# A change to a kernel

A Trainium2 kernel in raw Bass. Each change is traced through the code before it is run; then its result is given, and at the end why.

## The inputs

From the reference program:

~~~python
kernel_name = 'mk_decoder_postln_d1_seqx_r4_c6f8db'
~~~

The reference program's inputs, by name, type and shape:

~~~text
x: float32 [1, 2048, 256]
ctx_1024: float32 [1, 1601, 256]
L0_attn_Wq: float32 [256, 1024]
L0_attn_Wkv: float32 [256, 2048]
L0_attn_Wout: float32 [1024, 256]
L0_attn_b_out: float32 [256]
L0_attn_pos_emb: float32 [64, 64]
L0_xattn_Wq: float32 [256, 256]
L0_xattn_bq: float32 [256]
L0_xattn_Wk: float32 [256, 256]
L0_xattn_bk: float32 [256]
L0_xattn_Wv: float32 [256, 256]
L0_xattn_bv: float32 [256]
L0_xattn_Wo: float32 [256, 256]
L0_xattn_bo: float32 [256]
L0_ffn_U1: float32 [256, 64]
L0_ffn_V1: float32 [64, 1024]
L0_ffn_b1: float32 [1024]
L0_ffn_U2: float32 [1024, 64]
L0_ffn_V2: float32 [64, 256]
L0_ffn_b2: float32 [256]
~~~

## The kernel

This version passes the check below. Parts that the changes do not touch are left out, as marked.

~~~python
import concourse.bass as bass
from concourse import mybir
from contextlib import ExitStack
F32 = mybir.dt.float32
F32R = mybir.dt.float32r
I16 = mybir.dt.int16
I32 = mybir.dt.int32
ALU = mybir.AluOpType
ACT = mybir.ActivationFunctionType
AX = mybir.AxisListType
N, D = 2048, 256
H, C, T = 16, 64, 64
P = 128
NT = N // P
DC = D // P
BANK = 512
PAIRS = NT // 2
G = H * PAIRS
# ... lines 19 to 33 left out
LASTP = G - PAIRS
LASTV = G - NT
# ... lines 36 to 41 left out
def wait_apart(eng, sem, value, waited):
    eng.wait_ge(sem, value)
    eng.sem_inc(waited, 1)
# ... lines 45 to 51 left out
        self.last = [2, 3, 4, 5]
# ... lines 53 to 55 left out
    bank, i = ct // 4, ct % 4
# ... lines 57 to 63 left out
    return {"cx": take(MT, D), "Wk2": take(DC, D), "bk": take(1, DC)[:, 0, :]}
def load_early(eng, A, loaded):
    c, parts = A["ctx_1024"][0], early_parts(A)
    eng.dma_start(parts["cx"][:, 0:MT - 1, :],
                  c[0:(MT - 1) * P, :].rearrange("(t p) d -> p t d", p=P)).then_inc(loaded, 16)
    eng.dma_start(parts["cx"][0:MR, MT - 1, :], c[(MT - 1) * P:M, :]).then_inc(loaded, 16)
    eng.dma_start(parts["Wk2"], A["L0_xattn_Wk"].rearrange("(c p) n -> p c n", p=P)).then_inc(loaded, 16)
    for k in range(DC):
        eng.dma_start(parts["bk"][:, k:k + 1],
                      A["L0_xattn_bk"][k * P:(k + 1) * P].rearrange("(p a) -> p a", a=1)).then_inc(loaded, 16)
def attention(nc, A):
    x, Wq, Wkv, pos = A["x"], A["L0_attn_Wq"], A["L0_attn_Wkv"], A["L0_attn_pos_emb"]
    ident, attn, furthest_all, started, waited = A["ident"], A["attn"], A["furthest_all"], A["ident_ready"], A["waited"]
    with ExitStack() as ctx:
        def sb(name, shape, dt=F32):
            return ctx.enter_context(nc.sbuf_tensor(name, shape, dt))
        def pb(name, shape, dt=F32):
            return ctx.enter_context(nc.psum_tensor(name, shape, dt))
        def sem(name):
            return ctx.enter_context(nc.semaphore(name))
        xT = A["xT"]
        xv = sb("xv", [P, DC, P])
        wqk = sb("wqk", [P, DC, 3 * C])
        wv = sb("wv", [P, DC, 2 * C])
        qk = sb("qk", [P, 2, 2, QK])
        qk_scale = sb("qk_scale", [P, 2])
# ... lines 90 to 96 stand in the diff
        k_near = sb("k_near", [C, 2, W + T])
        q_now = sb("q_now", [P, 2 * P])
        probs = sb("probs", [P, 2, N])
        probsT = sb("probsT", [P, 2, NT, P])
        table = sb("table", [P, T])
        tanh = sb("tanh", [P, 2, W])
        passed = sb("passed", [P, 2, W])
        near_table_in = sb("near_table_in", [P, 2, W])
        behind = sb("behind", [P, 2, W])
        cut = sb("cut", [P, 2, W])
        rnd = sb("rnd", [P, 2, W])
        frac = cut
        dist = sb("dist", [P, 2, W], I16)
        even = sb("even", [P, 2, W], I16)
        mask = sb("mask", [P, BITS, 2, W], I16)
        z = sb("z", [P, 2, 2, W])
        prod = sb("prod", [P, 2, W])
        corr = prod
        zeros = sb("zeros", [P, W])
        bias_half = sb("bias_half", [P, 1])
        bias_rnd = sb("bias_rnd", [P, 1])
        bias_dist = sb("bias_dist", [P, 1])
        posx = cut[:, 0, 0:T]
        mx = sb("mx", [P, 2, 4])
        nbias = sb("nbias", [P, 2])
        rsum = sb("rsum", [P, 2])
        Sc = pb("Sc", [P, 4 * BANK])
        rings = pb("rings", [P, 2, BANK])
        ring = [rings[:, i, :] for i in range(2)]
        out = pb("out", [P, BANK])
        turns = pb("turns", [P, BANK])
        xs = probs[:, :, :].rearrange("p a (t d) -> p (a t) d", d=D)
        near_win = rings[:, :, 0:W]
        near_E = rings[:, :, W:W + T]
        x_in = [sem(f"x_in{j}") for j in range(NT // 4)]
        pos_in = sem("pos_in")
        w_in = sem("w_in")
        xv_in = sem("xv_in")
        far_in = sem("far_in")
        now_in = sem("now_in")
        consts = sem("consts")
        dve_consts = sem("dve_consts")
        compared = sem("compared")
        tabled = sem("tabled")
        slot_full = sem("slot_full")
        slot_out = sem("slot_out")
        near_full = sem("near_full")
        near_out = sem("near_out")
        bank_full = sem("bank_full")
        exp_done = sem("exp_done")
        out_full = sem("out_full")
        v_in = sem("v_in")
# ... lines 149 to 154 stand in the diff
        bias_ready = sem("bias_ready")
        rsum_done = sem("rsum_done")
        scanned = sem("scanned")
        shifted = sem("shifted")
        step_in = sem("step_in")
        rounded = sem("rounded")
        dist_in = sem("dist_in")
        z_in = sem("z_in")
        prod_done = sem("prod_done")
        corr_done = sem("corr_done")
        block = ctx.enter_context(nc.Block())
        UNIT = 3
        def queries(h, odd, block, unit=None):
            half = slice(0, C) if odd else slice(C, P)
            if unit is None:
                return qk[half, h % 2, int(odd), bass.ds(block // 2 * STEP, STEP)]
            return qk[half, h % 2, int(odd), bass.ds(block // 2 * STEP + unit * P, P)]
        SCANS = ["scan 0", "scan 1"]
        SC = len(SCANS)
        CHAIN = ["mask 6", "even", "mask 5", "shift 6", "mask 4", "shift 5", "mask 3", "shift 4", "mask 2",
                 "shift 3", "fractions", "shift 2", "mask 1", "mask 0", "shift 1", "slopes", "last shift"]
        CH = len(CHAIN)
        @block.sync
        def _(sp):
            for j in range(NT // 4):
# ... lines 180 to 182 left out
            for half in range(2):
                sp.dma_start(cut[half * C:(half + 1) * C, 0, 0:T], pos[:, :]).then_inc(pos_in, 16)
            def load_far(g, odd):
                h, t = g // PAIRS, g % PAIRS
                for i in range(2):
                    rows = slice(0, C) if i else slice(C, P)
                    sp.dma_start(q_far[rows, :], queries(h, odd, t, i)).then_inc(far_in, 16)
            def load_near(h):
                sp.dma_start(k_near[:, h % 2, 0:W], qk[C:P, h % 2, 1, HALF - W:HALF]).then_inc(k_near_in, 16)
            def load_now(g, odd):
                h, t = g // PAIRS, g % PAIRS
                sp.dma_start(q_now[0:C, :], queries(h, odd, t)).then_inc(now_in, 16)
                sp.dma_start(q_now[C:P, :], queries(h, odd, t)).then_inc(now_in, 16)
            def weights(h, values=True):
                for part in range(2):
                    sp.dma_start(wqk[:, :, part * 2 * C:part * 2 * C + C],
                                 Wq[:, bass.ds(h * C, C)].rearrange("(c p) n -> p c n", p=P)).then_inc(w_in, 16)
                sp.dma_start(wqk[:, :, C:2 * C],
                             Wkv[:, bass.ds(h * C, C)].rearrange("(c p) n -> p c n", p=P)).then_inc(w_in, 16)
                if values:
                    sp.dma_start(wv[:, :, :],
                                 Wkv[:, bass.ds((h + 1) // 2 * 2 * C + H * C, 2 * C)]
                                 .rearrange("(c p) n -> p c n", p=P)).then_inc(w_in, 16)
            def load_tile(g):
                sp.dma_start(xv[:, :, :], xT[:, :, bass.ds((g % NT) * P, P)]).then_inc(xv_in, 16)
# ... lines 208 to 223 left out
            def body(g, odd, late=False, first=False, tile=True, far=True, head=False, near=False):
                base = slots_before(g, late)
                if far:
                    wait_apart(sp, near_full, g + 2, waited)
                    wait_apart(sp, slot_out, 8 + 2 * PAIRS if first else base - 4, waited)
                    load_far(g + 2, odd)
# ... lines 230 to 233 left out
                load_now(g + 1, not odd)
# ... lines 235 to 242 left out
            body(0, False, first=True)
# ... lines 244 to 247 left out
            weights(2)
            with sp.Fori(1, LASTV // PAIRS - 1) as h:
                body(h * PAIRS, False, head=True)
                body(h * PAIRS + 1, True, near=True)
                with sp.Fori(2, PAIRS, 2) as t:
                    body(h * PAIRS + t, False)
                    body(h * PAIRS + t + 1, True)
                weights(h + 2)
            body(LASTV - PAIRS, False, head=True)
            body(LASTV - PAIRS + 1, True, near=True)
            with sp.Fori(LASTV - PAIRS + 2, LASTV, 2) as g:
                body(g, False)
                body(g + 1, True)
            weights(H - 1, values=False)
            body(LASTV, False, tile=False, head=True)
            body(LASTV + 1, True, tile=False, near=True)
            with sp.Fori(LASTV + 2, LASTP, 2) as g:
                body(g, False, tile=False)
                body(g + 1, True, tile=False)
            sp.wait_ge(slot_full, slots_before(LASTP - 1, False) + Slots().values + 1)
            load_early(sp, A, A["ctx_in"])
            body(LASTP, False, late=True, tile=False, head=True)
            body(LASTP + 1, True, late=True, tile=False)
            with sp.Fori(LASTP + 2, G - 2, 2) as g:
                body(g, False, late=True, tile=False)
                body(g + 1, True, late=True, tile=False)
# ... lines 274 to 288 stand in the diff
                pool.wait_ge(near_out, c * 2 + 2)
                if not (isinstance(c, int) and c == 0):
                    wait_apart(pool, corr_done, c, waited)
                nc.gpsimd.tensor_copy(z[:, 0, :, :], near_table_in[:, :, :]).then_inc(z_in, 1)
            def products(c):
                pool.wait_ge(shifted, c * CH + CH)
                nc.gpsimd.tensor_tensor(prod[:, :, 1:W], frac[:, :, 1:W], z[:, 1, :, 1:W],
                                        ALU.mult).then_inc(prod_done, 1)
            def corrections(c):
                wait_apart(pool, prod_done, c + 1, waited)
                nc.gpsimd.tensor_tensor(corr[:, :, 1:W], prod[:, :, 1:W], z[:, 0, :, 1:W],
                                        ALU.add).then_inc(corr_done, 1)
            def furthest(c):
                wait_apart(pool, scanned, c * SC + SC, waited)
                nc.gpsimd.tensor_copy(furthest_all[:, bass.ds(c * 2, 2)], behind[:, :, 0]).then_inc(compared, 1)
            pool.wait_ge(dve_consts, 5)
            furthest(0)
            start_table(0)
            products(0)
            corrections(0)
            furthest(1)
            with pool.Fori(1, G - 1) as c:
                start_table(c)
                products(c)
                corrections(c)
                furthest(c + 1)
            start_table(G - 1)
            products(G - 1)
            corrections(G - 1)
        @block.scalar
        def _(act):
            for s in range(8):
# ... lines 321 to 327 stand in the diff
                act.wait_ge(slot_full, base + k + 1)
                nc.scalar.activation(qk[:, h % 2, int(odd), bass.ds(b // 2 * STEP, STEP)], ring[k % 2][:, 0:STEP],
                                     ACT.Copy, scale=qk_scale[:, int(odd):int(odd) + 1])\
                    .then_inc(slot_out, 2 if alone else 1)
            def first_values(s, base):
                act.wait_ge(slot_full, base + 2)
                nc.scalar.activation(V[:, 0:2, bass.ds(s * 2, 2), 0:C].rearrange("p e t c -> p t e c"),
                                     ring[1][:, 0:4 * C].rearrange("p (t e c) -> p t e c", c=C, e=2),
                                     ACT.Copy).then_inc(slot_out, 1)
            def values(g, base, k):
                act.wait_ge(slot_full, base + k + 1)
                nc.scalar.activation(V[:, bass.ds((g // NT + 1) % 2 * 2, 2), g % NT, 0:C],
                                     ring[k % 2][:, 0:2 * C].rearrange("p (e c) -> p e c", c=C),
                                     ACT.Copy).then_inc(slot_out, 1)
            def near_tanh(c):
                act.wait_ge(near_full, c + 1)
                nc.scalar.activation(tanh[:, :, :],
                                     near_win, ACT.Tanh, scale=-0.5).then_inc(near_out, 1)
            def steps(c):
                act.wait_ge(near_out, c * 2 + 1)
                nc.scalar.activation(passed[:, :, :], tanh[:, :, :], ACT.Identity,
                                     scale=0.5, bias=bias_half[:, :]).then_inc(step_in, 1)
            def positions(c):
                act.wait_ge(scanned, c * SC + SC)
                nc.scalar.activation(rnd[:, :, :], behind[:, :, :], ACT.Identity, scale=TO_STEPS,
                                     bias=bias_rnd[:, :]).then_inc(rounded, 1)
# ... lines 354 to 357 left out
            def near_table(c, first=False):
                if not first:
                    wait_apart(act, z_in, c, waited)
                nc.scalar.activation(near_table_in[:, :, W - T:W], near_E, ACT.Copy).then_inc(near_out, 1)
            for s in range(PAIRS):
                project(s, s % 2 == 0, 8 + s * 2, 0)
                first_values(s, 8 + s * 2)
                if s == WINDOW0:
                    near_tanh(0)
                    near_table(0, first=True)
                    steps(0)
                    positions(0)
                    distances(0)
                if s == WINDOW1:
                    near_tanh(1)
                    near_table(1)
                    steps(1)
            def transposed(u, base, slots, sets=range(4)):
                for s in sets:
                    k = slots[s]
                    act.wait_ge(slot_full, base + k + 1)
                    nc.scalar.activation(probsT[:, u, 4 * s:4 * s + 4, :],
                                         ring[k % 2][:, :].rearrange("p (t q) -> p t q", q=P),
                                         ACT.Copy).then_inc(slot_out, 1)
            def scale(g, u):
                h, t = g // PAIRS, g % PAIRS
# ... lines 384 to 390 stand in the diff
                nc.scalar.activation(halves[:, :, :], out[:, 0:2 * P].rearrange("p (u q) -> p u q", q=P),
                                     ACT.Copy).then_inc(halves_out, 1)
            def exp_half(g, u, half):
                if half == 0:
                    act.wait_ge(bias_ready, g * 2 + u + 1)
                cols = slice(half * 2 * BANK, (half + 1) * 2 * BANK)
                nc.scalar.activation(probs[:, u, cols], Sc[:, cols], ACT.Exp, bias=nbias[:, u:u + 1],
                                     accum_out=sums[:, u, half:half + 1]).then_inc(exp_done, 1)
            def body(g, odd, late=False, first=False, second=False, proj=True, val=True, far=True, near=True):
                base = slots_before(g, late)
                at = Slots()
                if near:
                    positions(g + 1)
                    distances(g + 1)
                if not first:
                    transposed(0, base, at.late, (2, 3))
                    transposed(1, base, at.last)
                exp_half(g, 0, 0)
                exp_half(g, 0, 1)
                if not first and not second:
                    scale(g - 2, 0)
                    scale(g - 2, 1)
                if far:
                    near_tanh(g + 2)
                    near_table(g + 2)
# ... lines 416 to 419 left out
                if not first:
                    empty_halves(g - 1)
                if proj:
                    project(g + PAIRS, not odd, base, at.qk, alone=not val)
                if val:
                    values(g, base, at.values)
            body(0, False, first=True)
            body(1, True, second=True)
# ... lines 428 to 433 left out
            with act.Fori(LASTP, G - 2, 2) as g:
                body(g, False, late=True, proj=False, val=False)
                body(g + 1, True, late=True, proj=False, val=False)
            body(G - 2, False, late=True, proj=False, val=False, far=False)
            body(G - 1, True, late=True, proj=False, val=False, far=False, near=False)
            base, at = slots_before(G, True), Slots()
            transposed(0, base, at.late, (2, 3))
            transposed(1, base, at.last)
            scale(G - 2, 0)
            scale(G - 2, 1)
            empty_halves(G - 1)
            scale(G - 1, 0)
            scale(G - 1, 1)
        @block.tensor
        def _(pe):
            pe.wait_ge(started, 2)
            for s in range(8):
# ... lines 451 to 453 left out
                for j in range(4):
                    last = nc.tensor.transpose(ring[s % 2][:, j * P:(j + 1) * P],
                                               xs[:, s // 2 * 4 + j, s % 2 * P:(s % 2 + 1) * P],
                                               ident[:, :])
                last.then_inc(slot_full, 1)
            def project(s, odd, base, k, weights_at, alone=False):
                b = (s + 7) % PAIRS
                pe.wait_ge(w_in, weights_at)
                pe.wait_ge(slot_out, base + k - 1)
                at = 0 if odd else C
                for c in range(DC):
                    last = nc.tensor.matmul(ring[k % 2][:, 0:STEP], wqk[:, c, at:at + 2 * C],
                                            xT[:, c, bass.ds(b * STEP, STEP)],
                                            start=c == 0, stop=c == DC - 1)
                last.then_inc(slot_full, 2 if alone else 1)
            def project_values(s, base, k, ahead=False):
                if not ahead:
                    pe.wait_ge(xv_in, (s - PAIRS) * 16 + 16)
                pe.wait_ge(slot_out, base + k - 1)
                for i in range(2 if ahead else 1):
                    for c in range(DC):
                        tile = xT[:, c, (2 * s + i) * P:(2 * s + i + 1) * P] if ahead else xv[:, c, :]
                        last = nc.tensor.matmul(ring[k % 2][:, i * 2 * C:(i + 1) * 2 * C],
                                                tile, wv[:, c, :],
                                                start=c == 0, stop=c == DC - 1)
                last.then_inc(slot_full, 1)
            def window(c, par):
                pe.wait_ge(far_in, c * 32 + 32)
                for i in range(2):
                    rows = slice(0, C) if i else slice(C, P)
                    keys = k_near[:, par, :] if i else qk[C:P, par, 1, HALF - W:QK]
# ... lines 485 to 491 stand in the diff
                    pe.wait_ge(near_out, 2 if s == WINDOW0 + 1 else 4)
                project(s, s % 2 == 0, 8 + s * 2, 0, 64)
                project_values(s, 8 + s * 2, 1, ahead=True)
                if s == WINDOW0:
                    pe.wait_ge(tabled, 2)
                    pe.wait_ge(k_near_in, 16)
                    pe.wait_ge(slot_out, 8 + 2 * s + 2)
                    window(0, 0)
                if s == WINDOW1:
                    pe.wait_ge(slot_out, 8 + 2 * s + 2)
                    window(1, 0)
            def logits(par, u, half):
                cols = slice(half * BANK, (half + 1) * BANK)
                for r in range(2):
                    rows = slice(r * C, (r + 1) * C)
                    bank = half * 2 + r
                    last = nc.tensor.matmul(Sc[:, bank * BANK:(bank + 1) * BANK], q_now[rows, u * P:(u + 1) * P],
                                            qk[rows, par, r, cols], start=True, stop=True)
                last.then_inc(bank_full, 1)
            def transposes(u, base, slots, s):
                k = slots[s]
                pe.wait_ge(slot_out, base + k - 1)
                for j in range(4):
                    last = nc.tensor.transpose(ring[k % 2][:, j * P:(j + 1) * P],
                                               probs[:, u, (4 * s + j) * P:(4 * s + j + 1) * P], ident[:, :])
                last.then_inc(slot_full, 1)
            def outputs(g, base, slots, tiles, empty=True):
                if tiles[0] == 0:
                    if empty:
                        pe.wait_ge(halves_out, g)
                    wait_apart(pe, v_in, g // PAIRS * 16 + 16, waited)
                for t in tiles:
                    if t % 4 == 0:
                        pe.wait_ge(slot_out, base + slots[t // 4] + 1)
                    half = t % 2 * C
                    last = nc.tensor.matmul(out[half:half + C, 0:2 * P], V_now[:, token_tile(t), :],
                                            probsT[:, :, t, :], start=t < 2, stop=t >= NT - 2)
                if tiles[-1] == NT - 1:
                    last.then_inc(out_full, 1)
# ... lines 531 to 538 stand in the diff
                base = slots_before(g, late)
                at = Slots()
                pe.wait_ge(now_in, g * 32 + 32)
                if first:
                    pe.wait_ge(slot_out, 8 + 2 * PAIRS)
                if not first:
                    wait_apart(pe, exp_done, g * 4 - 1, waited)
                logits(par, 0, 0)
                if not first:
                    wait_apart(pe, exp_done, g * 4, waited)
                if new_keys:
                    wait_apart(pe, slot_out, base - 1, waited)
                logits(par, 0, 1)
                if not first:
                    transposes(0, base, at.late, 2)
                    transposes(0, base, at.late, 3)
                    transposes(1, base, at.last, 0)
                    transposes(1, base, at.last, 1)
                    if not second:
                        turns_of(g - 2)
                    transposes(1, base, at.last, 2)
                    transposes(1, base, at.last, 3)
                    outputs(g - 1, base, at.last, range(EARLY_TILES), empty=not second)
                if far:
                    wait_apart(pe, slot_out, base + at.now[0], waited)
                    window(g + 2, par if far_par is None else far_par)
# ... lines 565 to 572 left out
                if not first:
                    outputs(g - 1, base, at.last, range(EARLY_TILES, NT))
                if proj:
                    weights_at = (g // PAIRS) * 64 + 128 if val else H * 64 - 16
                    project(g + PAIRS, not odd, base, at.qk, weights_at, alone=not val)
# ... lines 578 to 580 left out
                if start == 0:
                    body(at, False, par, new_keys=True, **kw)
                    body(at + 1, True, par, **kw)
                with pe.Fori(2, PAIRS - 2, 2) as t:
                    body(at + t, False, par, **kw)
                    body(at + t + 1, True, par, **kw)
                if "late" in kw:
                    return
                body(at + PAIRS - 2, False, par, far_par=1 - par, **kw)
                body(at + PAIRS - 1, True, par, far_par=1 - par, **kw)
            body(0, False, 0, first=True)
            body(1, True, 0, second=True)
            head(0, 0, start=2)
            for h in range(1, H - 2):
                head(h * PAIRS, h % 2)
            head(LASTV, 0, val=False)
            head(LASTP, 1, late=True, proj=False, val=False)
            body(G - 2, False, 1, late=True, proj=False, val=False, far=False)
            body(G - 1, True, 1, late=True, proj=False, val=False, far=False)
            base, at = slots_before(G, True), Slots()
            pe.wait_ge(exp_done, 4 * G)
            transposes(0, base, at.late, 2)
            transposes(0, base, at.late, 3)
            transposes(1, base, at.last, 0)
            transposes(1, base, at.last, 1)
            turns_of(G - 2)
            transposes(1, base, at.last, 2)
            transposes(1, base, at.last, 3)
            outputs(G - 1, base, at.last, range(NT))
            pe.wait_ge(scaled, 2 * (G - 1))
            turns_of(G - 1)
        @block.vector
        def _(dve):
            nc.vector.memset(zeros[:, :], 0.0).then_inc(dve_consts, 1)
            nc.vector.memset(bias_half[:, :], 0.5).then_inc(dve_consts, 1)
            nc.vector.memset(bias_rnd[:, :], RND).then_inc(dve_consts, 1)
            nc.vector.memset(bias_dist[:, :], -2.0 * RND).then_inc(dve_consts, 1)
            nc.vector.memset(z[:, :, :, :], 0.0).then_inc(dve_consts, 1)
            dve.wait_ge(dve_consts, 5)
            dve.wait_ge(pos_in, 32)
            nc.vector.tensor_scalar(table[:, :], posx[:, ::-1], cut[:, 0, T - 1:T], float(C) ** 0.5,
                                    ALU.subtract, ALU.mult).then_inc(tabled, 1)
            dve.wait_ge(tabled, 1)
            for par in range(2):
                nc.vector.tensor_copy(k_near[:, par, W:W + T], table[0:C, :])
                last = nc.vector.tensor_copy(qk[C:P, par, 1, HALF:QK], table[C:P, :])
            last.then_inc(tabled, 1)
            def after_scan(c, step):
                wait_apart(dve, scanned, c * SC + (SCANS.index(step) + 1), waited)
            def after(c, step):
                wait_apart(dve, shifted, c * CH + (CHAIN.index(step) + 1), waited)
            def scan_positions(c):
                dve.wait_ge(step_in, c + 1)
                if not (isinstance(c, int) and c == 0):
                    wait_apart(dve, compared, c, waited)
                for i in range(2):
                    nc.vector.tensor_tensor_scan(behind[:, i, ::-1], passed[:, i, ::-1], zeros[:, :], -0.5,
                                                 ALU.add, ALU.add).then_inc(scanned, 1)
            def mask_of(c, b):
# ... lines 640 to 644 left out
            def fractions(c):
                after(c, "even")
                nc.vector.scalar_tensor_tensor(frac[:, :, :], even[:, :, :], -0.5, behind[:, :, :],
                                               ALU.mult, ALU.add).then_inc(shifted, 1)
# ... lines 649 to 673 left out
                mask_of(c, 3)
                shift(c, 4)
                mask_of(c, 2)
                shift(c, 3)
                fractions(c)
                shift(c, 2)
                mask_of(c, 1)
                mask_of(c, 0)
            def half_max(g, u, half):
                dve.wait_ge(bank_full, g * 4 + (u * 2 + half + 1))
                cols = slice(HALF, TAIL + 1) if half else slice(0, HALF)
                nc.vector.tensor_reduce(mx[:, u, half:half + 1], Sc[:, cols], AX.X, ALU.max).then_inc(dve_unit, 1)
            def window(g, u):
                wait_apart(dve, corr_done, g + 1, waited)
                nc.vector.tensor_tensor_reduce(Sc[:, TAIL + 1:N], Sc[:, TAIL + 1:N], corr[:, u, 1:W], 1.0, -3.0e38,
                                               ALU.add, ALU.max, mx[:, u, 2:3]).then_inc(dve_unit, 1)
            def bias(g, u):
                dve.wait_ge(dve_unit, g * 2 * UNIT + (u * UNIT + UNIT))
                nc.vector.tensor_reduce(nbias[:, u:u + 1], mx[:, u, 0:3], AX.X, ALU.max,
                                        negate=True).then_inc(bias_ready, 1)
            def add_halves(g):
                dve.wait_ge(exp_done, g * 4 + 4)
                nc.vector.tensor_reduce(rowsum[:, :], sums[:, :, :], AX.X, ALU.add).then_inc(summed, 1)
            def invert(g, used=True):
                wait_apart(dve, summed, g + 1, waited)
# ... lines 699 to 704 stand in the diff
                if not first:
                    add_halves(g - 1)
                half_max(g, 0, 1)
                window(g, 0)
# ... lines 709 to 714 stand in the diff
                bias(g, 1)
                if chain:
                    shift(c, 1)
                if not first:
                    invert(g - 1, used=not second)
                if scan:
                    scan_positions(c + 1)
                if chain:
                    slopes(c)
                    last_shift(c)
            scan_positions(0)
            first_shifts(0)
            shift(0, 1)
            slopes(0)
            last_shift(0)
            scan_positions(1)
            body(0, first=True)
            body(1, second=True)
            with dve.Fori(2, LASTP) as g:
                body(g)
            with dve.Fori(LASTP, G - 2) as g:
# ... lines 736 to 744 stand in the diff
    with ExitStack() as ctx:
        def sb(name, shape, dt=F32):
            return ctx.enter_context(nc.sbuf_tensor("all_" + name, shape, dt))
        def pb(name, shape, dt=F32):
            return ctx.enter_context(nc.psum_tensor("all_" + name, shape, dt))
        def sem(name):
            return ctx.enter_context(nc.semaphore("all_" + name))
        satrow = sb("satrow", [P, 1])
        satone = sb("satone", [1, 1])
        flag = sb("flag", [1, 1], I32)
        xT = sb("xT", [P, DC, N])
        xv = sb("xv", [P, DC, 2 * P])
        wq = sb("wq", [P, DC, C])
        wk = sb("wk", [P, DC, C])
        wv = sb("wv", [P, DC, C])
        qT = sb("qT", [C, N])
        kT = sb("kT", [C, N])
        V = sb("V", [P, NT, VW])
        q_now = sb("q_now", [C, P])
        posx = sb("posx", [C, T])
        table = sb("table", [C, T])
        etab = sb("etab", [P, T])
        slope = sb("slope", [P, T])
        probs = sb("probs", [P, N])
        rem = sb("rem", [P, N])
# ... lines 770 to 774 left out
        rsum = sb("rsum", [P, 1])
# ... lines 776 to 787 left out
        consts = sem("consts")
# ... lines 789 to 812 left out
        def _(sp):
            with sp.If(needed(sp) > 0):
# ... lines 815 to 822 left out
                with sp.Fori(0, H) as h:
                    wait_apart(sp, slot_full, h * HEAD + X_SLOTS, waited)
                    for dst, src, lo in ((wq, Wq, 0), (wk, Wkv, 0), (wv, Wkv, H * C)):
                        sp.dma_start(dst[:, :, :], src[:, bass.ds(h * C + lo, C)]
# ... lines 827 to 831 left out
        def _(act):
            with act.If(needed(act) > 0):
                def empty(n, par, dst, src, **kw):
                    act.wait_ge(slot_full, n + 1)
                    nc.scalar.activation(dst, src, ACT.Copy, **kw).then_inc(slot_out, 1)
                act.wait_ge(consts, 2)
                for s in range(X_SLOTS):
                    half, c = s // 4, s % 4 // 2
                    at = half * N // 2 + s % 2 * BANK
                    empty(s, s % 2, xT[:, c, at:at + BANK], ring[s % 2][:, :])
                with act.Fori(0, H) as h:
# ... lines 843 to 851 left out
                    with act.Fori(0, NT) as t:
                        u = h * NT + t
                        act.wait_ge(slot_out, h * HEAD + t * 4 + (X_SLOTS + PROJ))
                        nc.scalar.activation(q_now[:, :], qT[:, bass.ds(t * P, P)], ACT.Copy).then_inc(q_ready, 1)
                        act.wait_ge(logits_full, u + 1)
                        nc.scalar.activation(probs[:, :], Sc[:, :], ACT.Tanh, scale=0.5).then_inc(tanh_done, 1)
                        nc.scalar.activation(etab[:, :], tab[:, 0:T], ACT.Copy).then_inc(etab_done, 1)
# ... lines 859 to 865 left out
        def _(pe):
            pe.wait_ge(sat_done, 1)
            nc.tensor.transpose(out[0:1, 0:P], satrow[:, 0:1], ident[:, :]).then_inc(sat_turned, 1)
            with pe.If(needed(pe) > 0):
                for s in range(X_SLOTS):
                    half, c = s // 4, s % 4 // 2
                    pe.wait_ge(x_in, 16 * half + 16)
                    if s >= 2:
                        pe.wait_ge(slot_out, s - 1)
                    for j in range(4):
                        lo = (s % 2 * 4 + j) * D + c * P
                        last = nc.tensor.transpose(ring[s % 2][:, j * P:(j + 1) * P], xs[:, lo:lo + P], ident[:, :])
                    last.then_inc(slot_full, 1)
                pe.wait_ge(slot_out, X_SLOTS)
                pe.wait_ge(consts, 4)
                with pe.Fori(0, H) as h:
# ... lines 882 to 900 left out
                    with pe.Fori(0, NT) as t:
# ... lines 902 to 909 left out
                        for s in range(4):
                            wait_apart(pe, slot_out, h * HEAD + t * 4 + (X_SLOTS + PROJ + s - 1), waited)
                            for j in range(4):
                                lo = (4 * s + j) * P
                                last = nc.tensor.transpose(ring[s % 2][:, j * P:(j + 1) * P], probs[:, lo:lo + P],
                                                           ident[:, :])
# ... lines 916 to 922 left out
        def _(pool):
            with pool.If(needed(pool) > 0):
                nc.gpsimd.memset(V[:, :, C:VW], 1.0).then_inc(consts, 1)
        @block.vector
        def _(dve):
# ... lines 928 to 932 left out
            with dve.If(needed(dve) > 0):
                nc.vector.memset(ones[:, :], 1.0).then_inc(consts, 1)
                dve.wait_ge(pos_in, 16)
                nc.vector.tensor_scalar(table[:, :], posx[:, :][:, ::-1], posx[:, T - 1:T], float(C) ** 0.5,
                                        ALU.subtract, ALU.mult).then_inc(consts, 1)
                nc.vector.memset(slope[:, :], 0.0).then_inc(consts, 1)
                dve.wait_ge(consts, 4)
                def after(u, n):
                    wait_apart(dve, stepped, u * STEPS + n, waited)
                with dve.Fori(0, H) as h:
                    with dve.Fori(0, NT) as t:
                        u = h * NT + t
                        wait_apart(dve, tanh_done, u + 1, waited)
                        nc.vector.tensor_tensor_scan(rem[:, ::-1], probs[:, ::-1], ones[:, :], 0.0,
                                                     ALU.add, ALU.add).then_inc(stepped, 1)
# ... lines 948 to 954 left out
                        nc.vector.tensor_scalar(slope[:, 1:T], slope[:, 1:T], 0.5, None, ALU.mult)\
                            .then_inc(stepped, 1)
                        nc.vector.tensor_scalar(enc[:, :], rem[:, :], 0.0, etab[:, T - 1:T],
                                                ALU.mult, ALU.add).then_inc(stepped, 1)
                        after(u, 5)
                        with dve.Fori(0, T - 1) as p:
# ... lines 961 to 964 left out
                            nc.vector.scalar_tensor_tensor(enc[:, :], piece[:, :], slope[:, bass.ds(T - 1 - p, 1)],
                                                           enc[:, :], ALU.mult, ALU.add)
                            nc.vector.tensor_scalar(rem[:, :], rem[:, :], -2.0, None, ALU.add).then_inc(pieced, 1)
                            wait_apart(dve, pieced, at + 2, piece_waited)
                        nc.vector.tensor_tensor(enc[:, :], Sc[:, :], enc[:, :], ALU.add).then_inc(stepped, 1)
# ... lines 970 to 973 left out
                        nc.vector.reciprocal(rsum[:, :], out[:, C:VW]).then_inc(rsum_done, 1)
                        wait_apart(dve, rsum_done, u + 1, waited)
                        nc.vector.tensor_scalar(attn[:, t, bass.ds(h * C, C)], out[:, 0:C], rsum[:, 0:1],
                                                None, ALU.mult).then_inc(out_read, 1)
def cross_and_ffn(nc, A, out):
    with ExitStack() as ctx:
        def sb(name, shape, dt=F32):
            return ctx.enter_context(nc.sbuf_tensor(name, shape, dt))
        def pb(name, shape, dt=F32):
            return ctx.enter_context(nc.psum_tensor(name, shape, dt))
        def sem(name):
            return ctx.enter_context(nc.semaphore(name))
        ident, attn, started, waited = A["ident"], A["attn"], A["ident_ready"], A["waited"]
# ... lines 987 to 1037 left out
        half = sb("half", [P, 1])
# ... lines 1039 to 1099 left out
        def _(sp):
# ... lines 1101 to 1117 left out
            def load(t):
                sp.dma_start(at[:, :], attn[:, t, :]).then_inc(at_in, 16)
                sp.dma_start(xin[:, :], A["x"][0, bass.ds(t * P, P), :]).then_inc(xin_in, 16)
            def store(t):
                wait_apart(sp, res_done, t + 1, waited)
                sp.dma_start(out[0, bass.ds(t * P, P), :], res[:, :]).then_inc(stored, 16)
# ... lines 1124 to 1139 left out
        def _(pool):
            nc.gpsimd.memset(half[:, :], -0.5).then_inc(const2, 1)
# ... lines 1142 to 1146 left out
            nc.gpsimd.tensor_tensor(bo[:, :], bo[:, :], bvo[:, :], ALU.add).then_inc(const2, 1)
            pool.wait_ge(const2, 3)
            def inverse_deviation(k, norm):
                wait_apart(pool, var_done, k + 1, waited)
                nc.gpsimd.tensor_scalar(ve[:, norm:norm + 1], mv[:, norm, 1:2], EPS, 1.0,
                                        ALU.add, ALU.mult).then_inc(eps_done, 1)
                pool.wait_ge(eps_done, k + 1)
                nc.gpsimd.tensor_tensor(rstd[:, norm:norm + 1], ve[:, norm:norm + 1], half[:, :],
                                        ALU.pow).then_inc(rstd_done, 1)
            def input_residual(t):
# ... lines 1157 to 1160 left out
                nc.gpsimd.tensor_tensor(xb[:, :], xin[:, :], b_out[:, :], ALU.add).then_inc(xb_done, 1)
            def body(t, X=True, Z=True):
                s = numbered(NORM, ("X" if X else "") + ("Z" if Z else ""))
                base = at_iteration(NORM, t, 0)
                if Z:
                    inverse_deviation(base + s["x2"], 1)
                    pool.wait_ge(x2_done, t)
                    nc.gpsimd.tensor_tensor(x2b[:, :], x2[:, :], b2[:, :], ALU.add).then_inc(x2b_done, 1)
                if X:
# ... lines 1170 to 1172 left out
                    nc.gpsimd.tensor_tensor(x1b[:, (t + 1) % 2, :], x1[:, :], bo[:, :], ALU.add)\
# ... lines 1174 to 1184 left out
            nc.gpsimd.tensor_tensor(x2b[:, :], x2[:, :], b2[:, :], ALU.add).then_inc(x2b_done, 1)
            inverse_deviation(base + 1, 2)
        @block.scalar
        def _(act):
            act.wait_ge(const2, 2)
            act.wait_ge(ctx_in, EARLY * 16)
            def empty(n, dst, src, func=ACT.Copy, par=None, **kw):
# ... lines 1192 to 1212 left out
            def body(t, stages):
                s = numbered(ORDER, stages)
                base = at_iteration(ORDER, t, CTX_SLOTS) if stages != "Z" else end_of(ORDER, CTX_SLOTS)
                def out_of(name, dst, src, func=ACT.Copy, **kw):
# ... lines 1217 to 1261 left out
        def _(pe):
# ... lines 1263 to 1266 left out
            for c in range(DC):
                for b, (lo, w) in enumerate(MB):
                    if n >= 2:
                        pe.wait_ge(slot_out, n - 1)
                    for j in range((w + P - 1) // P):
                        rows = min(P, w - j * P)
                        last = nc.tensor.transpose(ring[n % 2][:, j * P:j * P + rows],
                                                   cx[0:rows, 4 * b + j, c * P:(c + 1) * P], ident[0:rows, 0:rows])
# ... lines 1275 to 1287 left out
            for e in range(DC):
                for c in range(DC):
                    last = nc.tensor.transpose(ring[n % 2][:, e * D + c * P:e * D + (c + 1) * P],
                                               Wv2[:, c, e * P:(e + 1) * P], ident[:, :])
            done(last)
            pe.wait_ge(slot_out, n)
            for e in range(DC):
                last = nc.tensor.transpose(ring[(n + 1) % 2][:, e * P:(e + 1) * P], bv[:, e * P:(e + 1) * P],
                                           ident[:, :])
# ... lines 1297 to 1321 left out
            def body(t, stages):
# ... lines 1323 to 1335 left out
                def two_transposes(name, src):
                    r = slot(name)
                    for c in range(DC):
                        last = nc.tensor.transpose(r[:, c * P:(c + 1) * P], src[:, c * P:(c + 1) * P], ident[:, :])
# ... lines 1340 to 1346 left out
                def four_transposes(name, src, first, count=4, last_rows=P):
                    r = slot(name)
                    for j in range(count):
                        lo = (first + j) * P
                        w = last_rows if j == count - 1 else P
                        last = nc.tensor.transpose(r[0:w, j * P:(j + 1) * P], src[:, lo:lo + w], ident[:, :])
# ... lines 1353 to 1448 left out
        def _(dve):
            def summed_up(mk, y, residual):
                dve.wait_ge(misc_full, mk + 1)
                nc.vector.tensor_tensor(y[:, :], misc[:, 0:D], residual, ALU.add).then_inc(misc_read, 1)
# ... lines 1453 to 1457 left out
            def scaled(k, which, y, dst, signal):
                dve.wait_ge(rstd_done, k + 1)
                nc.vector.tensor_scalar(dst[:, :], y[:, :], mv[:, which, 0:1], rstd[:, which:which + 1],
                                        ALU.subtract, ALU.mult).then_inc(signal, 1)
            def body(t, stages):
# ... lines 1463 to 1474 left out
                if Z:
                    scaled(base + s["x2"], 1, y2, x2, x2_done)
# ... lines 1477 to 1483 left out
                if X:
# ... lines 1485 to 1489 left out
                    scaled(base + s["x1"], 0, y1, x1, x1_done)
                if Y:
# ... lines 1492 to 1495 left out
                    nc.vector.scalar_tensor_tensor(y2[:, :], acc[:, 0:D], rs[:, 0:1], x1b[:, t % 2, :],
                                                   ALU.mult, ALU.add).then_inc(y2_done, 1)
                if Z:
# ... lines 1499 to 1503 left out
                    scaled(base + s["x3"], 2, y3, res, res_done)
# ... lines 1505 to 1515 left out
def layer(nc, A, out):
    ctx = ExitStack()
    with ctx:
        def sb(name, shape, dt=F32):
            return ctx.enter_context(nc.sbuf_tensor(name, shape, dt))
        A["attn"] = sb("attn", [P, NT, H * C])
        A["xT"] = sb("xT", [P, DC, N])
        A["ctx_in"] = ctx.enter_context(nc.semaphore("ctx_in"))
        A["ident"] = ident = sb("ident", [P, P])
        A["furthest_all"] = sb("furthest_all", [P, 2 * G])
        A["waited"] = ctx.enter_context(nc.semaphore("waited"))
        A["ident_ready"] = ident_ready = ctx.enter_context(nc.semaphore("ident_ready"))
        with nc.Block() as block:
            @block.gpsimd
            def _(pool):
                nc.gpsimd.memset(ident[:, :], 0.0).then_inc(ident_ready, 1)
                pool.wait_ge(ident_ready, 1)
                nc.gpsimd.affine_select(out=ident[:, :], in_=ident[:, :], compare_op=ALU.not_equal, fill=1.0,
                                        base=0, pattern=[[-1, P]], channel_multiplier=1).then_inc(ident_ready, 1)
# ... lines 1535 to 1555 left out
~~~

## The check

Each version is built for the chip and then run in the instruction-level simulator with its race detector on. The run must end, and the outputs must be finite and agree with the reference within bounds. A version can fail by a data race, a semaphore race, a deadlock, NaN or inf, wrong values, a read of memory that it has not written, or a refusal by the build. The simulator fills memory that was never written with NaN and refuses most reads of bytes that still belong to an earlier tile.

## Change 1, to the kernel above

~~~diff
--- before.py
+++ after.py
@@ -90,7 +90,6 @@
         V = sb("V", [P, 4, NT, C])
         V_now = sb("V_now", [P, NT, C])
         halves = sb("halves", [P, 2, P])
-        fold = sb("fold", [P, C])
         sums = sb("sums", [P, 2, 2])
         rowsum = sb("rowsum", [P, 2])
         q_far = sb("q_far", [P, P])
@@ -149,6 +148,7 @@
         halves_out = sem("halves_out")
         k_near_in = sem("k_near_in")
         turned = sem("turned")
+        added = sem("added")
         scaled = sem("scaled")
         summed = sem("summed")
         dve_unit = sem("dve_unit")
@@ -274,15 +274,10 @@
             body(G - 2, False, late=True, tile=False, far=False)
         @block.gpsimd
         def _(pool):
-            nc.gpsimd.memset(fold[:, :], 0.0).then_inc(consts, 1)
             nc.gpsimd.memset(near_table_in[:, :, :], 0.0).then_inc(consts, 1)
-            for half in range(2):
-                pool.wait_ge(consts, 2 + half)
-                nc.gpsimd.affine_select(out=fold[:, :], in_=fold[:, :], compare_op=ALU.not_equal, fill=1.0,
-                                        base=-half * C, pattern=[[-1, C]], channel_multiplier=1).then_inc(consts, 1)
-            pool.wait_ge(consts, 4)
             for odd in range(2):
                 of_q, of_k = (slice(0, C), slice(C, P)) if odd else (slice(C, P), slice(0, C))
+                pool.wait_ge(consts, 1 + 2 * odd)
                 nc.gpsimd.memset(qk_scale[of_q, odd:odd + 1], C ** -0.5).then_inc(consts, 1)
                 nc.gpsimd.memset(qk_scale[of_k, odd:odd + 1], 1.0).then_inc(consts, 1)
             def start_table(c):
@@ -321,7 +316,7 @@
                 act.wait_ge(slot_full, s + 1)
                 nc.scalar.activation(xT[:, s % 2, s // 2 * BANK:(s // 2 + 1) * BANK], ring[s % 2][:, :],
                                      ACT.Copy).then_inc(slot_out, 1)
-            act.wait_ge(consts, 8)
+            act.wait_ge(consts, 5)
             act.wait_ge(dve_consts, 5)
             def project(s, odd, base, k, alone=False):
                 h, b = s // PAIRS, (s + 7) % PAIRS
@@ -384,7 +379,7 @@
                 if u == 0:
                     act.wait_ge(rsum_done, g + 1)
                     wait_apart(act, turned, g + 1, waited)
-                nc.scalar.activation(attn[:, t * 2 + u, bass.ds(h * C, C)], turns[:, u * C:(u + 1) * C], ACT.Copy,
+                nc.scalar.activation(attn[:, t * 2 + u, bass.ds(h * C, C)], turns[:, u * P:u * P + C], ACT.Copy,
                                      scale=rsum[:, u:u + 1]).then_inc(scaled, 1)
             def empty_halves(g):
                 act.wait_ge(out_full, g + 1)
@@ -485,7 +480,6 @@
                     last = nc.tensor.matmul(rings[:, i, 0:W + T], q_far[rows, :], keys,
                                             start=True, stop=True)
                 last.then_inc(near_full, 1)
-            pe.wait_ge(consts, 4)
             pe.wait_ge(slot_out, 8)
             for s in range(PAIRS):
                 if s == WINDOW0 + 1 or s == WINDOW1 + 1:
@@ -531,8 +525,7 @@
             def turns_of(g):
                 pe.wait_ge(halves_out, g + 1)
                 for u in range(2):
-                    last = nc.tensor.matmul(turns[:, u * C:(u + 1) * C], halves[:, u, :], fold[:, :],
-                                            start=True, stop=True)
+                    last = nc.tensor.transpose(turns[:, u * P:(u + 1) * P], halves[:, u, :], ident[:, :])
                 last.then_inc(turned, 1)
             def body(g, odd, par, late=False, first=False, proj=True, val=True, far=True, far_par=None,
                      second=False, new_keys=False):
@@ -699,6 +692,13 @@
                 if used:
                     wait_apart(dve, scaled, g * 2, waited)
                 nc.vector.reciprocal(rsum[:, :], rowsum[:, :]).then_inc(rsum_done, 1)
+            def add_other_halves(g):
+                h, t = g // PAIRS, g % PAIRS
+                wait_apart(dve, scaled, g * 2 + 2, waited)
+                for u in range(2):
+                    o = attn[:, t * 2 + u, bass.ds(h * C, C)]
+                    nc.vector.scalar_tensor_tensor(o, turns[:, u * P + C:(u + 1) * P], rsum[:, u:u + 1], o,
+                                                   ALU.mult, ALU.add).then_inc(added, 1)
             def body(g, late=False, first=False, second=False, chain=True, scan=True):
                 c = g + 1
                 half_max(g, 0, 0)
@@ -709,6 +709,8 @@
                 bias(g, 0)
                 if chain:
                     first_shifts(c)
+                if not first and not second:
+                    add_other_halves(g - 2)
                 half_max(g, 1, 0)
                 half_max(g, 1, 1)
                 window(g, 1)
@@ -736,9 +738,11 @@
                 body(g, late=True)
             body(G - 2, late=True, scan=False)
             body(G - 1, late=True, chain=False, scan=False)
+            add_other_halves(G - 2)
             dve.wait_ge(rsum_done, G - 1)
             add_halves(G - 1)
             invert(G - 1)
+            add_other_halves(G - 1)
 def general_attention(nc, A):
     x, Wq, Wkv, pos = A["x"], A["L0_attn_Wq"], A["L0_attn_Wkv"], A["L0_attn_pos_emb"]
     ident, attn, furthest_all, waited = A["ident"], A["attn"], A["furthest_all"], A["waited"]
~~~

### Trace

1. The diff, in its order.
 - `fold` [P, C] is dropped from SBUF.
 - Semaphore `added` is new.
 - Pool: the `fold` memset, two `affine_select` calls and `wait_ge(consts, 4)` go. `wait_ge(consts, 1 + 2 * odd)` comes.
 - ACT: the `consts` wait goes from 8 to 5.
 - ACT `scale`: source columns become `u*P : u*P+C` of `turns`.
 - PE: `wait_ge(consts, 4)` goes.
 - PE `turns_of`: two fold matmuls become two transposes through `ident` into `turns[:, u*P:(u+1)*P]`.
 - DVE: new `add_other_halves(g)` reads `turns`, `rsum` and `attn`, writes `attn`, and increments `added`.
 - DVE calls it in `body(g)` for g-2, and at the end for G-2 and G-1.

2. Constants. Pool now raises `consts` by 1 (near_table_in), then 2 (odd=0), then 2 (odd=1), a total of 5. The waits are 1 and 3, each on Pool's own finished increments, so both are met. ACT's `wait_ge(consts, 5)` therefore covers both `qk_scale` columns. The removed PE wait guarded `fold` only. PE still has `pe.wait_ge(started, 2)`, which covers the `ident` memset and affine_select.

3. Values. `halves[:, u, :]` is [128, 128]: rows 0..63 are sums over even tiles, rows 64..127 over odd tiles (`half = t % 2 * C`). Its transpose puts even sums in columns u*128..u*128+63 and odd sums in u*128+64..u*128+127. ACT writes even·rsum, and DVE adds odd·rsum. That equals the folded sum times rsum. Columns reach 256 of 512, one bank, and nothing accumulates there.

4. Operand legality. `scalar_tensor_tensor` has one PSUM tensor input (`turns`), one SBUF tensor input (`o`) and an SBUF pointer scalar. The Trainium skill's PSUM page allows a VectorE instruction one PSUM tensor input. Start partitions are all 0. All dtypes are fp32.

5. Could the new DVE wait deadlock? In `body(g)`, DVE waits `scaled >= 2(g-2)+2 = 2g-2` before `half_max(g, 1, 0)`. ACT reaches `scale(g-2, ·)` in its `body(g)` after `exp_half(g, 0, 1)`, which needs `bias_ready >= 2g+1`; DVE issued `bias(g, 0)` just before. `scale(g-2, 0)` needs `rsum_done >= g-1`, from `invert(g-2)` in DVE `body(g-1)`, and `turned >= g-1`, from `turns_of(g-2)` in PE `body(g)`. That PE call needs `halves_out >= g-1`, from `empty_halves(g-2)` in ACT `body(g-1)`. PE's transposes before it need `slot_out` from `transposed` calls that ACT places ahead of `exp_half`. For g=2: scaled 2, rsum_done 1, turned 1, all reachable. At the tail, `add_other_halves(G-2)` with G=128 waits `scaled >= 254`, given by ACT's tail `scale(G-2, ·)`, which needs `rsum_done >= 127` from `invert(126)` in `body(127)`. No cycle.

6. Read-after-write into the new DVE instruction. `turns` comes from PE through `turned`, ACT and `scaled`. `o` comes from ACT's `scale` through the same `scaled` count. `rsum` came from DVE's `invert`, and ACT waited on `rsum_done` before `scale`, so the count covers it too. These close.

7. Write-after-read on `turns`, steady state. DVE now also reads `turns`; what holds PE's next overwrite? `turns_of` prints only `pe.wait_ge(halves_out, g + 1)`. No line waits on `added`, a name introduced here and used only in its `then_inc`. Indirect order for a middle trip, g=10: `add_other_halves(8)` runs in DVE `body(10)`; the overwrite is `turns_of(9)` in PE `body(11)`. PE `body(11)` first does `wait_apart(pe, exp_done, 44)`. The 44th `exp_done` comes from `exp_half(10, 1, 1)`, after `bias_ready >= 22`, raised by `bias(10, 1)`. That instruction stands on DVE after `add_other_halves(8)`, with waits on `dve_unit` between; the Trainium skill states that VectorE's queue is strict FIFO. So DVE's read comes first. The steady state closes through the exp chain, without `added`.

8. The same for the end. `turns_of(G-2)` = `turns_of(126)` follows `pe.wait_ge(exp_done, 4 * G)` = 512, which needs `bias(127, 1)`, behind `add_other_halves(125)` in `body(127)`. Ordered.
 Next is `turns_of(127)`. PE lines: `outputs(G - 1, ...)`, `pe.wait_ge(scaled, 2 * (G - 1))` = 254, then inside `turns_of` `wait_ge(halves_out, 128)`. The DVE tail read is `add_other_halves(126)`: `wait_apart(dve, scaled, 254, waited)`, then two reads of `turns`.
 Both engines are released by the same `scaled` 254. Could another wait carry DVE's read to PE? `halves_out` 128 comes from `empty_halves(127)`, whose wait is `out_full >= 128`, raised by PE's own `outputs(127)`. Those outputs need `halves_out` 127, `v_in` and `slot_out`; the `slot_out` increments come from ACT's `transposed`, which wait `slot_full` only. The 512th `exp_done` depends on `bias(127, 1)`, which precedes the tail call on DVE. None of these lies after `add_other_halves(126)`.
 The `rsum_done` 128 raised by `invert(127)` does come after it, but only ACT's `scale(127, 0)` waits on that, and it also needs `turned` 128, after the overwrite. So no path exists.

9. Consequence. The PE transposes of g=127 write columns 0..255 of the `turns` bank while DVE may still read columns 64..127 and 192..255 for g=126. The Trainium skill says a TensorE write and a VectorE read on one bank and quadrant at the same time raise a collision, and the chip does not arbitrate. Before the change, ACT was the sole reader, and `scaled` 254 covered it; the wait was left on that count.

10. Last read. `add_other_halves(127)` waits `scaled >= 256`, after `turned` 128, and nothing overwrites `turns` afterwards in this stage. No fault there.

11. Weighing: setup, arithmetic, operands and deadlock all close, as does the steady overwrite. The tail overwrite of `turns` by `turns_of(G - 1)` is unordered with DVE's read for G-2, whatever the schedule. The race detector should report it as a PE write against a DVE read in the `turns` bank, before any output is compared.

Verdict before the run: it fails with a data race (chance of passing: 5 in 100).

### Result

The version failed with a data race.

~~~text
PsumBankConflict: PSUM bank conflict (core 0): PE WRITE(turns) and the earlier DVE READ(turns) both use PSUM bank 7, partitions 0-31, and nothing orders them: the earlier instruction is DVE instruction #4230 and engine PE is only synchronized with DVE instructions through #4228.
Prior Instruction I-14479 : DVE TensorScalarPtr out=[dt.float32@attn_set+14272:[[16384, 128], [1, 64]]] in=[dt.float32@turns_set+192:[[512, 128], [1, 64]], dt.float32@rsum_set+1:[[2, 128], [1, 1]], dt.float32@attn_set+14272:[[16384, 128], [1, 64]]] op0=AluOpType.mult reverse0=False op1=AluOpType.add reverse1=False apply_transpose=False is_tensor_scalar_addr=False is_scalar_tensor_tensor=True is_tensor_tensor_scan=False negate_second_output=False  update:S[added]++1
Current Instruction I-13864 :  PE Matmult wait:S[halves_out]>=128 out=[dt.float32@turns_set:[[512, 128], [1, 128]]] in=[dt.float32@ident_set:[[128, 128], [1, 128]], dt.float32@halves_set:[[256, 128], [1, 128]]] start_tensor_calc=True stop_tensor_calc=True is_transpose=True tile_size=(128, 128) tile_position=(0, 0) 
~~~

## Trying a fix

Steps 8 and 9 found this fault. The prior instruction is DVE's `u = 1` read of `turns` at column 192 in `add_other_halves(G - 2)`; the current one is PE's `turns_of(G - 1)`, waiting `halves_out` >= 128. PE knows DVE only through #4228, not #4230.

~~~diff
--- before.py
+++ after.py
@@ -601,5 +601,5 @@
             transposes(1, base, at.last, 3)
             outputs(G - 1, base, at.last, range(NT))
-            pe.wait_ge(scaled, 2 * (G - 1))
+            pe.wait_ge(added, 2 * (G - 1))
             turns_of(G - 1)
         @block.vector
~~~

`added` reaches 254 when the second read for g = 126 ends. DVE waited for `scaled` 254 before those reads, so the new wait covers ACT's reads too. The next two increments wait for `scaled` 256, which needs `turned` 128 from behind this wait, so they cannot race with it. DVE's path to 254 needs only `turned` 127, so no deadlock arises. The remaining risk is a fault after this point that the stop hid. Chance of passing: 92 in 100.

The patched version passed the check.

The run confirms the forecast: the race is gone and nothing hidden behind it failed, though the patched version was not run on a chip. The patch cures the fault and keeps the whole change. It gives up only the overlap that was the race.

One statement in the forecast is too narrow: "DVE's path to 254 needs only `turned` 127". `scale(G - 2, 0)` also has `act.wait_ge(rsum_done, g + 1)`, so it needs `rsum_done` 127, which `invert(G - 2)` raises earlier.

## Why change 1 failed

A wait orders an overwrite behind a read only if its count depends on that read's completion; the count that released the reader does not. Before change 1 ACT was the sole reader of `turns`, so `scaled` covered every read.

On a chip, an overlap would do harm: the Trainium skill's PSUM page has a TensorE write and a VectorE read on one bank and quadrant raise `PSUM_COLLISION`, with wrong read data.

The trace in hindsight. The trace's verdict was right. Step 8 decided it, by finding that no wait of PE's before `turns_of(127)` lies behind `add_other_halves(126)`.

Step 7 has one false statement: "PE `body(11)` first does `wait_apart(pe, exp_done, 44)`". The code waits for `now_in`, then for `exp_done` 43 (`g * 4 - 1`), issues `logits(par, 0, 0)`, and then waits for 44. Its conclusion stands, as both counts come after `bias_ready` 22. The calls of `exp_half` for `u = 1`, on which this rests, are not printed; the counts of four per `g` in the waits on `exp_done` imply them.

Step 5's "No cycle" passed over left-out lines of the ACT and PE bodies. The patched version, which differs from the failing one only in the tail wait, settles in simulation the deadlock, arithmetic, operand and steady-state doubts.

To carry over. When a change adds a reader of a buffer on another engine, check each overwrite of that buffer (in PSUM, each write to its bank), the unrolled tail included, for a wait that the new reader's completion must precede, not merely the count that released the reader.
